# Gated-graph phase: the order in which the sync engine issues the transposes of starting states and of normalised rows

A Trainium2 kernel in raw Bass, reviewed for correctness before it was run.

## The reference

~~~python
import numpy as np
import jax
import jax.numpy as jnp
def _softmax(x, axis=-1):
    return jax.nn.softmax(x, axis=axis)
def _gelu(x):
    return jax.nn.gelu(x, approximate=True)
def _silu(x):
    return jax.nn.silu(x)
def _sigmoid(x):
    return jax.nn.sigmoid(x)
def _layernorm(x, axis=-1, eps=1e-05):
    m = jnp.mean(x, axis=axis, keepdims=True)
    v = jnp.var(x, axis=axis, keepdims=True)
    return (x - m) / jnp.sqrt(v + eps)
def _scatter_add(tgt, idx, src, axis=0):
    return tgt.at[idx].add(src)
def _segment_sum(src, seg, n):
    return jax.ops.segment_sum(src, seg, n)
kernel_name = 'mk_adj_ffn_d2_adj_r2_3c74ca'
def setup_inputs(seed: int=0):
    np.random.seed(seed)
    _w = jnp.asarray
    def _rec_inputs():
        import jax
        import jax.numpy as jnp
        _gk = jax.random.key(seed)
        x = -0.0002928 + 1 * jax.random.normal(jax.random.fold_in(_gk, 1), (128, 64, 128), jnp.float32)
        _a = jax.random.bernoulli(jax.random.fold_in(_gk, 2), 0.125, (128, 64, 64))
        adj = _a.astype(jnp.int32)
        _nm = jnp.ones((128, 64), dtype=bool)
        nodemask = jnp.where(_nm, 1.0, 0.0).astype(jnp.float32)
        return (x, adj, nodemask)
    x, adj, nodemask = _rec_inputs()
    def _L0_gnn_setup():
        import jax, jax.numpy as jnp
        import numpy as np
        OUT = 128
        NUM_LAYERS = 3
        def _gru_cell(inp, h, w_ih, w_hh, b_ih, b_hh):
            gi = inp @ w_ih.T + b_ih
            gh = h @ w_hh.T + b_hh
            i_r, i_z, i_n = jnp.split(gi, 3, axis=-1)
            h_r, h_z, h_n = jnp.split(gh, 3, axis=-1)
            r = jax.nn.sigmoid(i_r + h_r)
            z = jax.nn.sigmoid(i_z + h_z)
            n = jnp.tanh(i_n + r * h_n)
            return (1.0 - z) * n + z * h
        key = jax.random.key(seed)
        ks = jax.random.split(key, 8)
        B, N, D = (32, 256, 128)
        x = jax.random.normal(ks[0], (B, N, D), dtype=jnp.float32)
        adj = jax.random.randint(ks[1], (B, N, N), 0, 2, dtype=jnp.int32)
        s = 1.0 / np.sqrt(OUT)
        weight = jax.random.uniform(ks[2], (NUM_LAYERS, OUT, OUT), jnp.float32, -s, s)
        w_ih = jax.random.uniform(ks[3], (3 * OUT, OUT), jnp.float32, -s, s)
        w_hh = jax.random.uniform(ks[4], (3 * OUT, OUT), jnp.float32, -s, s)
        b_ih = jax.random.uniform(ks[5], (3 * OUT,), jnp.float32, -s, s)
        b_hh = jax.random.uniform(ks[6], (3 * OUT,), jnp.float32, -s, s)
        return {'x': x, 'adj': adj, 'weight': weight, 'w_ih': w_ih, 'w_hh': w_hh, 'b_ih': b_ih, 'b_hh': b_hh}
    _L0_gnn_all = _L0_gnn_setup()
    _L0_gnn_in = {k: v for k, v in _L0_gnn_all.items() if k in ('weight', 'w_ih', 'w_hh', 'b_ih', 'b_hh')}
    del _L0_gnn_all
    def _L0_ffn_setup():
        import jax, jax.numpy as jnp
        import numpy as np
        B, S, D, H, E, K = (8, 4096, 128, 512, 8, 2)
        key = jax.random.key(seed)
        ks = jax.random.split(key, 7)
        s_in = 1.0 / np.sqrt(D)
        s_hid = 1.0 / np.sqrt(H)
        return {'x': jax.random.normal(ks[0], (B, S, D), dtype=jnp.float32), 'Wg': jax.random.uniform(ks[1], (E, D), jnp.float32, -s_in, s_in), 'bg': jax.random.uniform(ks[2], (E,), jnp.float32, -s_in, s_in), 'W1': jax.random.uniform(ks[3], (E, H, D), jnp.float32, -s_in, s_in), 'b1': jax.random.uniform(ks[4], (E, H), jnp.float32, -s_in, s_in), 'W2': jax.random.uniform(ks[5], (E, D, H), jnp.float32, -s_hid, s_hid), 'b2': jax.random.uniform(ks[6], (E, D), jnp.float32, -s_hid, s_hid)}
    _L0_ffn_all = _L0_ffn_setup()
    _L0_ffn_in = {k: v for k, v in _L0_ffn_all.items() if k in ('Wg', 'bg', 'W1', 'b1', 'W2', 'b2')}
    del _L0_ffn_all
    def _L1_gnn_setup():
        import jax, jax.numpy as jnp
        import numpy as np
        D_MODEL = 128
        NUM_REL = 40
        def _direction(x, W, Wg, b, bg, adj, rel_ids):
            h = x @ W.T
            g = h @ Wg.T
            vals = (h[:, :, None, :] + b) * jax.nn.sigmoid(g[:, :, None, :] + bg)
            onehot = (adj[..., None] == rel_ids).astype(h.dtype)
            return jnp.einsum('bnmr,bmrd->bnd', onehot, vals)
        key = jax.random.key(seed)
        ks = jax.random.split(key, 16)
        B, N, d = (2, 256, D_MODEL)
        s = 0.02
        inp = {'node': jax.random.normal(ks[0], (B, N, d), dtype=jnp.float32), 'node_mask': jnp.ones((B, N), dtype=jnp.float32), 'adj_mat': jax.random.randint(ks[1], (B, N, N), 0, 41, dtype=jnp.int32), 'W_fwd': jax.random.normal(ks[2], (d, d), dtype=jnp.float32) * s, 'W_bwd': jax.random.normal(ks[3], (d, d), dtype=jnp.float32) * s, 'W_loop': jax.random.normal(ks[4], (d, d), dtype=jnp.float32) * s, 'Wg_fwd': jax.random.normal(ks[5], (d, d), dtype=jnp.float32) * s, 'Wg_bwd': jax.random.normal(ks[6], (d, d), dtype=jnp.float32) * s, 'Wg_loop': jax.random.normal(ks[7], (d, d), dtype=jnp.float32) * s, 'b_fwd': jax.random.normal(ks[8], (NUM_REL - 1, d), dtype=jnp.float32) * s, 'b_bwd': jax.random.normal(ks[9], (NUM_REL - 1, d), dtype=jnp.float32) * s, 'b_loop': jax.random.normal(ks[10], (1, d), dtype=jnp.float32) * s, 'bg_fwd': jax.random.normal(ks[11], (NUM_REL - 1, d), dtype=jnp.float32) * s, 'bg_bwd': jax.random.normal(ks[12], (NUM_REL - 1, d), dtype=jnp.float32) * s, 'bg_loop': jax.random.normal(ks[13], (1, d), dtype=jnp.float32) * s}
        return inp
    _L1_gnn_all = _L1_gnn_setup()
    _L1_gnn_in = {k: v for k, v in _L1_gnn_all.items() if k in ('W_fwd', 'W_bwd', 'W_loop', 'Wg_fwd', 'Wg_bwd', 'Wg_loop', 'b_fwd', 'b_bwd', 'b_loop', 'bg_fwd', 'bg_bwd', 'bg_loop')}
    del _L1_gnn_all
    def _L1_ffn_setup():
        import jax, jax.numpy as jnp
        import numpy as np
        TOP_K = 2
        LN_EPS = 1e-05
        key = jax.random.key(seed)
        ks = jax.random.split(key, 8)
        B, S, D, E, H = (16, 512, 128, 8, 512)
        x = jax.random.normal(ks[0], (B, S, D), dtype=jnp.float32)
        Wr = jax.random.normal(ks[1], (D, E), dtype=jnp.float32) * 0.1
        br = jnp.zeros((E,), dtype=jnp.float32)
        ln_g = jnp.ones((E, D), dtype=jnp.float32)
        ln_b = jnp.zeros((E, D), dtype=jnp.float32)
        W1 = jax.random.normal(ks[2], (E, D, H), dtype=jnp.float32) * (1.0 / np.sqrt(D))
        b1 = jnp.zeros((E, H), dtype=jnp.float32)
        W2 = jax.random.normal(ks[3], (E, H, D), dtype=jnp.float32) * (1.0 / np.sqrt(H))
        b2 = jnp.zeros((E, D), dtype=jnp.float32)
        return {'x': x, 'Wr': Wr, 'br': br, 'ln_g': ln_g, 'ln_b': ln_b, 'W1': W1, 'b1': b1, 'W2': W2, 'b2': b2}
    _L1_ffn_all = _L1_ffn_setup()
    _L1_ffn_in = {k: v for k, v in _L1_ffn_all.items() if k in ('Wr', 'br', 'ln_g', 'ln_b', 'W1', 'b1', 'W2', 'b2')}
    del _L1_ffn_all
    return {'x': x, 'adj': adj, 'nodemask': nodemask, 'L0_gnn_weight': _L0_gnn_in['weight'], 'L0_gnn_w_ih': _L0_gnn_in['w_ih'], 'L0_gnn_w_hh': _L0_gnn_in['w_hh'], 'L0_gnn_b_ih': _L0_gnn_in['b_ih'], 'L0_gnn_b_hh': _L0_gnn_in['b_hh'], 'L0_ffn_Wg': _L0_ffn_in['Wg'], 'L0_ffn_bg': _L0_ffn_in['bg'], 'L0_ffn_W1': _L0_ffn_in['W1'], 'L0_ffn_b1': _L0_ffn_in['b1'], 'L0_ffn_W2': _L0_ffn_in['W2'], 'L0_ffn_b2': _L0_ffn_in['b2'], 'L1_gnn_W_fwd': _L1_gnn_in['W_fwd'], 'L1_gnn_W_bwd': _L1_gnn_in['W_bwd'], 'L1_gnn_W_loop': _L1_gnn_in['W_loop'], 'L1_gnn_Wg_fwd': _L1_gnn_in['Wg_fwd'], 'L1_gnn_Wg_bwd': _L1_gnn_in['Wg_bwd'], 'L1_gnn_Wg_loop': _L1_gnn_in['Wg_loop'], 'L1_gnn_b_fwd': _L1_gnn_in['b_fwd'], 'L1_gnn_b_bwd': _L1_gnn_in['b_bwd'], 'L1_gnn_b_loop': _L1_gnn_in['b_loop'], 'L1_gnn_bg_fwd': _L1_gnn_in['bg_fwd'], 'L1_gnn_bg_bwd': _L1_gnn_in['bg_bwd'], 'L1_gnn_bg_loop': _L1_gnn_in['bg_loop'], 'L1_ffn_Wr': _L1_ffn_in['Wr'], 'L1_ffn_br': _L1_ffn_in['br'], 'L1_ffn_ln_g': _L1_ffn_in['ln_g'], 'L1_ffn_ln_b': _L1_ffn_in['ln_b'], 'L1_ffn_W1': _L1_ffn_in['W1'], 'L1_ffn_b1': _L1_ffn_in['b1'], 'L1_ffn_W2': _L1_ffn_in['W2'], 'L1_ffn_b2': _L1_ffn_in['b2']}
def reference(x, adj, nodemask, L0_gnn_weight, L0_gnn_w_ih, L0_gnn_w_hh, L0_gnn_b_ih, L0_gnn_b_hh, L0_ffn_Wg, L0_ffn_bg, L0_ffn_W1, L0_ffn_b1, L0_ffn_W2, L0_ffn_b2, L1_gnn_W_fwd, L1_gnn_W_bwd, L1_gnn_W_loop, L1_gnn_Wg_fwd, L1_gnn_Wg_bwd, L1_gnn_Wg_loop, L1_gnn_b_fwd, L1_gnn_b_bwd, L1_gnn_b_loop, L1_gnn_bg_fwd, L1_gnn_bg_bwd, L1_gnn_bg_loop, L1_ffn_Wr, L1_ffn_br, L1_ffn_ln_g, L1_ffn_ln_b, L1_ffn_W1, L1_ffn_b1, L1_ffn_W2, L1_ffn_b2):
    import jax
    import jax.numpy as jnp
    def _L0_gnn_ref(x, adj, weight, w_ih, w_hh, b_ih, b_hh):
        import jax, jax.numpy as jnp
        import numpy as np
        OUT = 128
        NUM_LAYERS = 3
        def _gru_cell(inp, h, w_ih, w_hh, b_ih, b_hh):
            gi = inp @ w_ih.T + b_ih
            gh = h @ w_hh.T + b_hh
            i_r, i_z, i_n = jnp.split(gi, 3, axis=-1)
            h_r, h_z, h_n = jnp.split(gh, 3, axis=-1)
            r = jax.nn.sigmoid(i_r + h_r)
            z = jax.nn.sigmoid(i_z + h_z)
            n = jnp.tanh(i_n + r * h_n)
            return (1.0 - z) * n + z * h
        A = (adj != 0).astype(x.dtype)
        h = x
        L = weight.shape[0]
        for i in range(L):
            m = jnp.einsum('bnd,de->bne', h, weight[i])
            aggr = jnp.einsum('bst,bsd->btd', A, m)
            h = _gru_cell(aggr, h, w_ih, w_hh, b_ih, b_hh)
        return h
    def _L0_ffn_ref(x, Wg, bg, W1, b1, W2, b2):
        import jax, jax.numpy as jnp
        import numpy as np
        B, S, D, H, E, K = (8, 4096, 128, 512, 8, 2)
        gate_scores = jnp.einsum('bsd,ed->bse', x, Wg) + bg
        topk_scores, topk_idx = jax.lax.top_k(gate_scores, K)
        topk_probs = jax.nn.softmax(topk_scores, axis=-1)
        combine = jnp.sum(topk_probs[..., None] * jax.nn.one_hot(topk_idx, E, dtype=x.dtype), axis=-2)
        out = jnp.zeros_like(x)
        for e in range(E):
            h = jax.nn.relu(jnp.einsum('bsd,hd->bsh', x, W1[e]) + b1[e])
            y = jnp.einsum('bsh,dh->bsd', h, W2[e]) + b2[e]
            out = out + combine[..., e:e + 1] * y
        return out
    def _L1_gnn_ref(node, node_mask, adj_mat, W_fwd, W_bwd, W_loop, Wg_fwd, Wg_bwd, Wg_loop, b_fwd, b_bwd, b_loop, bg_fwd, bg_bwd, bg_loop):
        import jax, jax.numpy as jnp
        import numpy as np
        D_MODEL = 128
        NUM_REL = 40
        def _direction(x, W, Wg, b, bg, adj, rel_ids):
            h = x @ W.T
            g = h @ Wg.T
            vals = (h[:, :, None, :] + b) * jax.nn.sigmoid(g[:, :, None, :] + bg)
            onehot = (adj[..., None] == rel_ids).astype(h.dtype)
            return jnp.einsum('bnmr,bmrd->bnd', onehot, vals)
        rels = jnp.arange(2, NUM_REL + 1, dtype=adj_mat.dtype)
        rel1 = jnp.array([1], dtype=adj_mat.dtype)
        adj_t = jnp.swapaxes(adj_mat, -1, -2)
        out = _direction(node, W_fwd, Wg_fwd, b_fwd, bg_fwd, adj_mat, rels)
        out = out + _direction(node, W_bwd, Wg_bwd, b_bwd, bg_bwd, adj_t, rels)
        out = out + _direction(node, W_loop, Wg_loop, b_loop, bg_loop, adj_t, rel1)
        return jax.nn.relu(out)
    def _L1_ffn_ref(x, Wr, br, ln_g, ln_b, W1, b1, W2, b2):
        import jax, jax.numpy as jnp
        import numpy as np
        TOP_K = 2
        LN_EPS = 1e-05
        B, S, D = x.shape
        N = B * S
        xt = x.reshape(N, D)
        logits = xt @ Wr + br
        probs = jax.nn.softmax(logits, axis=-1)
        top_p, top_idx = jax.lax.top_k(probs, TOP_K)
        weights = top_p / top_p.sum(axis=-1, keepdims=True)
        mu = xt.mean(axis=-1, keepdims=True)
        var = ((xt - mu) ** 2).mean(axis=-1, keepdims=True)
        xn = (xt - mu) * jax.lax.rsqrt(var + LN_EPS)
        xe = xn[None, :, :] * ln_g[:, None, :] + ln_b[:, None, :]
        h = jax.nn.gelu(jnp.einsum('end,edh->enh', xe, W1) + b1[:, None, :], approximate=False)
        y = jnp.einsum('enh,ehd->end', h, W2) + b2[:, None, :]
        y_tok = jnp.transpose(y, (1, 0, 2))
        sel = jnp.take_along_axis(y_tok, top_idx[:, :, None], axis=1)
        out = (weights[:, :, None] * sel).sum(axis=1)
        return out.reshape(B, S, D)
    x = x + _L0_gnn_ref(_layernorm(x, axis=-1), adj, L0_gnn_weight, L0_gnn_w_ih, L0_gnn_w_hh, L0_gnn_b_ih, L0_gnn_b_hh)
    x = x + _L0_ffn_ref(_layernorm(x, axis=-1), L0_ffn_Wg, L0_ffn_bg, L0_ffn_W1, L0_ffn_b1, L0_ffn_W2, L0_ffn_b2)
    x = x + _L1_gnn_ref(_layernorm(x, axis=-1), nodemask, adj, L1_gnn_W_fwd, L1_gnn_W_bwd, L1_gnn_W_loop, L1_gnn_Wg_fwd, L1_gnn_Wg_bwd, L1_gnn_Wg_loop, L1_gnn_b_fwd, L1_gnn_b_bwd, L1_gnn_b_loop, L1_gnn_bg_fwd, L1_gnn_bg_bwd, L1_gnn_bg_loop)
    x = x + _L1_ffn_ref(_layernorm(x, axis=-1), L1_ffn_Wr, L1_ffn_br, L1_ffn_ln_g, L1_ffn_ln_b, L1_ffn_W1, L1_ffn_b1, L1_ffn_W2, L1_ffn_b2)
    return x
_drawn_inputs = setup_inputs
def setup_inputs(seed=0):
    import zlib
    import numpy as np
    out = dict(_drawn_inputs(seed))
    spreads = {'L1_ffn_br': (0.0, 0.1),
     'L1_ffn_ln_g': (1.0, 0.2),
     'L1_ffn_ln_b': (0.0, 0.1),
     'L1_ffn_b1': (0.0, 0.1),
     'L1_ffn_b2': (0.0, 0.1)}
    factors = {'L1_gnn_Wg_loop': 2.772, 'L1_gnn_bg_loop': 4.938}
    for name, (base, spread) in spreads.items():
        noise = np.random.default_rng([zlib.crc32(name.encode()), seed]).standard_normal(out[name].shape)
        drawn = base * np.exp(spread * noise) if base else spread * noise
        out[name] = jnp.asarray(drawn.astype(out[name].dtype))
    for name, factor in factors.items():
        out[name] = (out[name] * factor).astype(out[name].dtype)
    return out
~~~

## The kernel before

This version passed the check below.

Parts that the change does not touch are left out, as marked.

~~~python
import math
from contextlib import ExitStack
import concourse.bass as bass
from concourse import mybir
F32 = mybir.dt.float32
F16 = mybir.dt.float16
I32 = mybir.dt.int32
ALU = mybir.AluOpType
ACT = mybir.ActivationFunctionType
AX_X = mybir.AxisListType.X
P = 128
NODES = 64
E = 8
HID = 512
CH = HID // P
LAYERS = 3
QUAD = 4
GT = 4
GW = GT * P
BLK = 512
HALF = BLK // 2
RING = 3
ROW = 2 * P + 8
EARLY = 5 * RING
CARRY = 4
RELS = 39
AS = 16.0
WS = 64.0
PS = AS * WS
EPS = 1e-5
BIG = 3.0e38
# ... lines 32 to 40 left out
def program(nc, ins, out):
    TOK = ins["x"].shape[0] * NODES
    NT = TOK // P
    NG = NT // GT
    FULL = (2 * TOK - E * (BLK - 1)) // BLK // RING * RING
    HALVES = (2 * TOK - FULL * BLK + E * (HALF - 1)) // HALF
    HALVES += -HALVES % (2 * RING)
    NBLK = FULL + HALVES // 2
# ... lines 49 to 51 left out
    with ExitStack() as ctx:
        def sb(name, shape, dt, c=ctx):
            return c.enter_context(nc.sbuf_tensor(name, shape, dt))
        CAP = TOK + BLK
        DUMP = E * CAP
        slots = [nc.dram_tensor(f"slots{m}", [DUMP + BLK, ROW // 2], I32).ap() for m in range(2)]
        kept = [nc.dram_tensor(f"kept{m}", [P, 2 * E * HID], F16).ap() for m in range(2)]
        second = nc.dram_tensor("second", [P, 2 * E * HID], F16).ap()
        results = [nc.dram_tensor(f"results{m}", [2 * TOK, P], F32).ap() for m in range(2)]
        X = sb("X", [P, NT, P], F32)
        ADJ = sb("ADJ", [P, NT, NODES], I32)
        MASK = sb("MASK", [P, NT, P], F16)
        W1 = sb("W1", [P, 2, E * HID], F16)
        W2 = sb("W2", [P, 2, E * CH * P], F16)
        EMPTY = W1[:, 0, 0:GT * ROW].rearrange("p (r c) -> p r c", r=GT)
        ROWS32 = sb("ROWS", [P, NT, ROW // 2], I32)
        ROWS = ROWS32[:, :, :].bitcast(F16)
# ... lines 69 to 76 left out
        WHH = sb("WHH", [P, 2, 3 * P], F16)
        WIH = sb("WIH", [P, LAYERS, 2, 3 * P], F16)
# ... lines 79 to 87 left out
        WREL = sb("WREL", [P, 3, 2, 2 * P], F16)
        WGATE = sb("WGATE", [P, 2, 2, E], F16)
        VT = sb("VT", [P, 112], F32)
# ... lines 91 to 93 left out
        S = sb("S", [P, NT, E], F32)
# ... lines 95 to 101 left out
        NV = C_B2 + 2 * E
        psum = ctx.enter_context(nc.psum_tensor("psum", [P, 8, 512], F32))
        banks = [psum[:, i, :] for i in range(8)]
        sent = [[ctx.enter_context(nc.semaphore(f"sent{m}_{part}")) for part in ("early", "late")] for m in range(2)]
        stored = [[ctx.enter_context(nc.semaphore(f"stored{m}_{j}")) for j in range(RING)] for m in range(2)]
# ... lines 107 to 113 left out
def phase(nc, *parts):
    had = list(nc.free_semaphores)
    with ExitStack() as keep:
        over = keep.enter_context(nc.semaphore("over"))
# ... lines 118 to 179 left out
def opening(nc, block, keep, over, ins, k):
    X, ADJ, MASK, ROWS, NG, NT, NBLK = (k[n] for n in ("X", "ADJ", "MASK", "ROWS", "NG", "NT", "NBLK"))
    banks, VT, ident, identf = k["banks"], k["VT"], k["ident"], k["identf"]
    W = (k["W1"], k["W2"])
    PARTS, WIDE, LOADS = 4, E * HID // 4, 4
    with ExitStack() as ctx:
        def sb(name, shape):
            return [ctx.enter_context(nc.sbuf_tensor(f"n_{name}{p}", shape, F32)) for p in range(2)]
        def one(name, shape, dt=F32):
            return ctx.enter_context(nc.sbuf_tensor("n_" + name, shape, dt))
        def sem(name):
            return keep.enter_context(nc.semaphore("n_" + name))
# ... lines 192 to 195 left out
        V = free[:, 0:P]
        SM = free[:, P:16 * P].rearrange("p (n d) -> p n d", d=P)
        ST = free[:, 16 * P:28 * P].rearrange("p (n d) -> p n d", d=P)
        prod = k["W2"][:, :, :].rearrange("p s n -> p (s n)").bitcast(F32)[:, 0:18 * P].rearrange("p (n d) -> p n d", n=6)
        EMPTY = k["EMPTY"]
# ... lines 201 to 209 left out
        NSMALL = 16 * 23
# ... lines 211 to 426 left out
class Route:
    def __init__(self, nc, ctx, keep, k, tag, T, room=None):
        def sb(name, shape, dt=F32):
            return ctx.enter_context(nc.sbuf_tensor(tag + "_" + name, shape, dt))
        def sem(name):
            return keep.enter_context(nc.semaphore(tag + "_" + name))
# ... lines 433 to 512 left out
class Blocks:
    def __init__(self, nc, ctx, keep, k, tag, room=None):
        def sb(name, shape):
            return ctx.enter_context(nc.sbuf_tensor(tag + "_" + name, shape, F32))
        N, M = max(EARLY, k["HALVES"]), k["NT"] * P // BLK
# ... lines 518 to 524 left out
        self.chain = keep.enter_context(nc.semaphore(tag + "_blocks"))
        self.links = 0
def whole_blocks(dve, k, B, more, op):
    link = linked(dve, B)
    M = k["NT"] * P // BLK
# ... lines 530 to 535 left out
def sum_up(dve, k, B):
    link = linked(dve, B)
    link(dve.tensor_tensor(B.cum[:, :, :], k["upto"][:, :, :],
                           B.full[:, :].rearrange("p (o e) -> p o e", o=1).to_broadcast([P, E, E]), ALU.mult))
    link(dve.tensor_reduce(B.upto[:, :], B.cum[:, :, :], AX_X, ALU.add))
def owners(dve, k, B, b0, n, size):
    link = linked(dve, B)
    past, row = B.past[:, 0:n, :], B.row[:, 0:n]
    link(dve.tensor_tensor(past, k["pages"][:, 0:n].rearrange("p (m o) -> p m o", o=1).to_broadcast([P, n, E]),
                           B.upto[:, :].rearrange("p (o e) -> p o e", o=1).to_broadcast([P, n, E]), ALU.is_ge))
    link(dve.tensor_reduce(row, past, AX_X, ALU.add))
    link(dve.tensor_scalar(row, row, float(E - 1), None, ALU.min))
    dve.tensor_copy(k["owner"][:, b0:b0 + n], row)
    each = BLK // size
    halves = 2 * min(b0, k["FULL"])
    marked = k["owned"][:, halves:halves + n * (2 // each)].rearrange("p (n h) -> p n h", h=2 // each)
    dve.tensor_scalar(marked, row.rearrange("p (n h) -> p n h", h=1).to_broadcast([P, n, 2 // each]),
                      -1.0, float(E), ALU.mult, ALU.add)
    link(dve.tensor_tensor(past, past, B.step[:, :].rearrange("p (o e) -> p o e", o=1).to_broadcast([P, n, E]), ALU.mult))
    link(dve.tensor_reduce(row, past, AX_X, ALU.add))
    link(dve.scalar_tensor_tensor(out=row, in0=k["pages"][:, 0:n], scalar=float(size), in1=row, op0=ALU.mult, op1=ALU.add))
def take(dve, k, B, n, out):
    link = linked(dve, B)
    link(dve.tensor_tensor(B.cut[:, :], B.upto[:, :], B.full[:, :], ALU.subtract))
    link(dve.tensor_scalar(B.cut[:, :], B.cut[:, :], float(n), None, ALU.min))
    link(dve.scalar_tensor_tensor(out=out, in0=B.upto[:, :], scalar=float(n), in1=B.cut[:, :],
                                  op0=ALU.min, op1=ALU.subtract))
def steps_past_taken(dve, k, B, size):
    link = linked(dve, B)
    taken = k["taken"]
    link(dve.tensor_scalar(B.step[:, :], B.full[:, :], -float(size), float(k["CAP"]), ALU.mult, ALU.add))
    link(dve.tensor_tensor(B.cut[:, 0:E - 1], taken[:, 1:E], taken[:, 0:E - 1], ALU.subtract))
    link(dve.scalar_tensor_tensor(out=B.step[:, 0:E - 1], in0=B.cut[:, 0:E - 1], scalar=float(BLK),
                                  in1=B.step[:, 0:E - 1], op0=ALU.mult, op1=ALU.add))
def early_table(dve, k, B, done):
    link = linked(dve, B)
    whole_blocks(dve, k, B, BLK, ALU.is_ge)
    sum_up(dve, k, B)
    link(dve.tensor_scalar(B.step[:, :], B.full[:, :], -float(BLK), float(k["CAP"]), ALU.mult, ALU.add))
    take(dve, k, B, EARLY, k["taken"][:, :])
    owners(dve, k, B, 0, EARLY, BLK)
    dve.tensor_copy(k["start_row"][:, 0:EARLY], B.row[:, 0:EARLY]).then_inc(done, 1)
def late_counts(dve, k, B, done):
    link = linked(dve, B)
    dve.tensor_copy(k["end_row"][:, :], k["base"][:, :]).then_inc(done, 1)
    whole_blocks(dve, k, B, BLK, ALU.is_ge)
    link(dve.tensor_tensor(B.full[:, :], B.full[:, :], k["taken"][:, :], ALU.subtract))
    steps_past_taken(dve, k, B, BLK)
    sum_up(dve, k, B)
def late_table(dve, k, B, done):
    link = linked(dve, B)
    taken, M = k["taken"], k["NT"] * P // BLK
    FULL, HALVES = k["FULL"], k["HALVES"]
    def rows_of(b0, n):
        link(dve.tensor_scalar(B.cut[:, 0:1], taken[:, 0:1], float(BLK), None, ALU.mult))
        return dve.tensor_scalar(k["start_row"][:, b0:b0 + n], B.row[:, 0:n], B.cut[:, 0:1], float(k["DUMP"]),
                                 ALU.add, ALU.min)
    owners(dve, k, B, EARLY, FULL - EARLY, BLK)
    link(rows_of(EARLY, FULL - EARLY))
    take(dve, k, B, FULL - EARLY, B.step[:, :])
    link(dve.tensor_tensor(taken[:, :], taken[:, :], B.step[:, :], ALU.add))
    link(dve.tensor_scalar(B.cut[:, :], taken[:, :], -2.0 * BLK, 2.0 * BLK, ALU.mult, ALU.add))
    link(dve.scalar_tensor_tensor(out=B.count[:, :], in0=B.count[:, :], scalar=2.0, in1=B.cut[:, :],
                                  op0=ALU.mult, op1=ALU.add))
    link(dve.tensor_tensor(B.reach[:, :, :], B.count[:, :].rearrange("p (e o) -> p e o", o=1).to_broadcast([P, E, M]),
                           k["marks"][:, :].rearrange("p (o m) -> p o m", o=1).to_broadcast([P, E, M]), ALU.is_gt))
    link(dve.tensor_reduce(B.full[:, :], B.reach[:, :, :], AX_X, ALU.add))
    steps_past_taken(dve, k, B, HALF)
    sum_up(dve, k, B)
    owners(dve, k, B, FULL, HALVES, HALF)
    rows_of(FULL, HALVES).then_inc(done, 1)
def gated_graph(nc, block, keep, over, ins, k, sent):
    X, MASK, ROWS, WHH, WIH, ADJ, S = (k[n] for n in ("X", "MASK", "ROWS", "WHH", "WIH", "ADJ", "S"))
    W2, VT, WGATE, NT = (k[n] for n in ("W2", "VT", "WGATE", "NT"))
    ident, gru_b, banks = k["ident"], k["gru_b"], k["banks"]
    QUADS = k["NG"] // QUAD
    PER = LAYERS * QUAD
    T = QUAD * GT
    LAST = PER * QUADS
    SEND0, SENDS = 9, 3
    PIECES = 8
    with ExitStack() as ctx:
        def sb(name, shape, dt):
            return ctx.enter_context(nc.sbuf_tensor(name, shape, dt))
        def sem(name):
            return keep.enter_context(nc.semaphore("a_" + name))
        four, two = range(QUAD), range(2)
        H = [sb(f"a_H{p}", [P, GW], F32) for p in four]
        hT_room = [sb(f"a_hT{p}", [P, 2, GW], F16) for p in range(QUAD + 1)]
        R, Z, Y = ([sb(f"a_{n}{j}", [P, GW], F32) for j in two] for n in ("R", "Z", "Y"))
        TT = [sb(f"a_TT{j}", [P, GW], F32) for j in two]
        tok = [sb(f"a_tok{p}", [P, 2, GT, P], F16) for p in four]
        agg = [sb(f"a_agg{j}", [P, 2, GW], F16) for j in two]
        norm = [sb(f"a_norm{j}", [P, GT, P], F32) for j in two]
        xT = [sb(f"a_xT{j}", [P, 2, GW], F16) for j in two]
        st, mv = ([sb(f"a_{n}{j}", [P, GT, w], F32) for j in two] for n, w in (("st", 6), ("mv", 2)))
        rstd = [sb(f"a_rstd{j}", [P, GT], F32) for j in two]
        most = sb("a_most", [P, PIECES], F32)
        above = sb("a_above", [P, PIECES], F16)
        begun, start_hi, start_lo = sem("begun"), sem("start_hi"), sem("start_lo")
        start_ps, tok_ps, tok_sb, end_ps, x_new = (sem(n) for n in ("start_ps", "tok_ps", "tok_sb", "end_ps", "x_new"))
        agg_ps, agg_hi, agg_lo, r_ps, z_ps, n_ps, hn_ps, r_sb, z_sb, y_sb = (
            sem(n) for n in ("agg_ps", "agg_hi", "agg_lo", "r_ps", "z_ps", "n_ps", "hn_ps", "r_sb", "z_sb", "y_sb"))
        t1, t2, n_sb, u_sb, zh_sb, h_new, h_hi, h_lo = (
            sem(n) for n in ("t1", "t2", "n_sb", "u_sb", "zh_sb", "h_new", "h_hi", "h_lo"))
        turned = [sem(f"turned{j}") for j in two]
        h_turned = [sem(f"h_turned{j}") for j in two]
        late_ps, late_sb = sem("late_ps"), sem("late_sb")
        lns = [sem(n) for n in ("stats", "aggr", "var", "rstd", "norm")]
        s_hi, s_lo, s_ps, score = (sem(n) for n in ("s_hi", "s_lo", "s_ps", "score"))
        ready, tabled, held = sem("ready"), sem("tabled"), sem("held")
        counted, flagged, total = sem("counted"), sem("flagged"), sem("total")
        second_kept = sem("second_kept")
        piece_in, piece_out = [sem(f"piece_in{j}") for j in four], [sem(f"piece_out{j}") for j in two]
        b_ps, gain_set, piece_hi, piece_lo, b_new = (sem(n) for n in ("b_ps", "gain_set", "piece_hi", "piece_lo", "b_new"))
        gain = sb("a_gain", [P, E], F32)
        spare = W2[:, :, :].rearrange("p s n -> p (s n)").bitcast(F32)
        n_q = 6 * T * E
        Q = Route(nc, ctx, keep, k, "q", T, spare[:, 0:n_q])
        B = Blocks(nc, ctx, keep, k, "q", spare[:, n_q:])
        raw = [spare[:, (4 + j) * HID:(5 + j) * HID] for j in four]
        cut = [sb(f"a_cut{j}", [P, 2, HID], F16)[:, :, :] for j in two]
        N_PIECE = 2 * E
        AG, TR, EB, SC = banks[0:4]
        TRh = TR[:, :].bitcast(F16).rearrange("p (s n) -> p s n", s=2)
        BR, BZ, BH, BN = banks[4:8]
        SB = [SC, EB]
        BIAS = SC[:, 256:256 + E * CH]
        FLAG = SC[:, 320:320 + PIECES]
        def hT(it, p):
            return hT_room[(QUAD * it + p) % (QUAD + 1)]
        def pieces_at(m):
            return [i for i in range(N_PIECE) if 1 + 2 * i // 3 == m]
        def steps(eng, step):
            for m in range(LAST):
                step(m, m // PER, m % PER // QUAD, m % QUAD)
        @block.sync
        def _(sp):
            def bring(i):
                e, j = i % E, i % 4
                src = ins["L1_ffn_W1"][e] if i < E else ins["L1_ffn_W2"][e].rearrange("(c p) d -> p c d", p=P)
                dst = raw[j] if i < E else raw[j].rearrange("p (c d) -> p c d", d=P)
                sp.dma_start(dst, src).then_inc(piece_in[j], 16)
            def keep(i):
                e = i % E
                sp.dma_start(k["kept"][i // E].rearrange("p (s n) -> p s n", s=2)[:, :, e * HID:(e + 1) * HID],
                             cut[i % 2]).then_inc(piece_out[i % 2], 16)
            def turn(g):
                sp.wait_ge(s_lo, g + 1)
                wait_from(sp, s_ps, g - 1)
                for q in range(GT):
                    sp.dma_start_transpose(xT[g % 2][:, :, q * P:(q + 1) * P], tile_of(ROWS, GT * g + q)[:, 0:2 * P])\
                        .then_inc(turned[g % 2], 16)
            def turn_start(g):
                it, p = g // QUAD, g % QUAD
                sp.wait_ge(end_ps, g - QUAD)
                for q in range(GT):
                    sp.dma_start_transpose(hT(it, p)[:, :, q * P:(q + 1) * P], tile_of(ROWS, GT * g + q)[:, 0:2 * P])\
                        .then_inc(h_turned[g % 2], 16)
            sp.dma_start(k["second"], W2[:, :, :].rearrange("p s n -> p (s n)")).then_inc(second_kept, 16)
            sp.wait_ge(second_kept, 16)
            for i in four:
                bring(i)
            for i in range(N_PIECE):
                sp.wait_ge(piece_lo, i + 1)
                keep(i)
                if i + 4 < N_PIECE:
                    if i < E:
                        sp.wait_ge(b_ps, i + 1)
                    bring(i + 4)
            turn_start(QUAD)
            for g in range(QUAD * (QUADS - 1)):
                if g % QUAD < QUAD - 1:
                    turn_start(g + QUAD + 1)
                elif g + QUAD + 1 < QUAD * QUADS:
                    last_start = g + QUAD + 1
                turn(g)
                if g % QUAD == QUAD - 1 and g + QUAD + 1 < QUAD * QUADS:
                    turn_start(last_start)
            for j in two:
                sp.wait_ge(piece_out[j], 16 * (N_PIECE // 2))
        @block.tensor
        def _(pe):
            def h_part(bank, n, it, p, c):
                return passes(pe, bank[:, :], lambda s: WHH[:, s, c * P:(c + 1) * P], lambda s: hT(it, p)[:, s, :],
                              True, c == 2)
            def agg_part(bank, l, j, c):
                return passes(pe, bank[:, :], lambda s: WIH[:, l, s, c * P:(c + 1) * P], lambda s: agg[j][:, s, :],
                              c == 2, True)
            def aggregate(m, it, l, p):
                wait_from(pe, agg_lo, m)
                if l:
                    pe.wait_ge(tok_sb, 2 * QUAD * it + QUAD * (l - 1) + p + 1)
                for q in range(GT):
                    t = GT * (QUAD * it + p) + q
                    for s in range(2):
                        h = tok[p][:, s, q, :] if l else tile_of(ROWS, t)[:, s * P:(s + 1) * P]
                        i = pe.matmul(AG[:, q * P:(q + 1) * P], h, tile_of(MASK, t),
                                      start=(q == 0 and s == 0), stop=(s == 1), skip_group_check=True)
                i.then_inc(agg_ps, 1)
            def turn_over(m, it, l, p):
                pe.wait_ge(h_lo, m - QUAD + 1)
                if l == 1 and p == 0:
                    pe.wait_ge(begun, (m // PER + 1) * QUAD)
                for s in range(2):
                    for q in range(GT):
                        i = pe.transpose(TRh[:, s, q * P:(q + 1) * P], hT(it, p)[:, s, q * P:(q + 1) * P], ident[:, :])
                i.then_inc(tok_ps, 1)
            def start(g):
                wait_from(pe, begun, g)
                for q in range(GT):
                    for s in range(2):
                        i = pe.matmul(TR[:, q * P:(q + 1) * P], tile_of(ROWS, GT * g + q)[:, s * P:(s + 1) * P],
                                      ident[:, :], start=(q == 0 and s == 0), stop=(s == 1), skip_group_check=True)
                i.then_inc(start_ps, 1)
            def end(it, p):
                pe.wait_ge(h_lo, PER * it + PER - QUAD + p + 1)
                wait_from(pe, x_new, QUAD * it + p)
                if p == 0:
                    wait_from(pe, score, QUAD * it)
                for q in range(GT):
                    for s in range(2):
                        i = pe.matmul(EB[:, q * P:(q + 1) * P], hT(it, p)[:, s, q * P:(q + 1) * P], ident[:, :],
                                      start=(q == 0 and s == 0), stop=(s == 1), skip_group_check=True)
                i.then_inc(end_ps, 1)
            def late_turn(p):
                g = QUAD * (QUADS - 1) + p
                pe.wait_ge(s_lo, g + 1)
                wait_from(pe, late_sb, p)
                for s in range(2):
                    for q in range(GT):
                        i = pe.transpose(TRh[:, s, q * P:(q + 1) * P],
                                         tile_of(ROWS, GT * g + q)[:, s * P:(s + 1) * P], ident[:, :])
                i.then_inc(late_ps, 1)
            def scores(g):
                if g < QUAD * (QUADS - 1):
                    pe.wait_ge(turned[g % 2], 64 * (g // 2 + 1))
                else:
                    pe.wait_ge(late_sb, g - QUAD * (QUADS - 1) + 1)
                wait_from(pe, score, g - 1)
                if g % QUAD == 0:
                    if g:
                        pe.wait_ge(Q.placed, g // QUAD)
                    else:
                        pe.wait_ge(b_new, 1)
                        pe.wait_ge(held, 1)
                if g % QUAD == 1:
                    pe.wait_ge(x_new, g + QUAD - 1)
                for q in range(GT):
                    i = passes(pe, SB[g % 2][:, q * E:(q + 1) * E], lambda s: xT[g % 2][:, s, q * P:(q + 1) * P],
                               lambda s: WGATE[:, 0, s, :], q == 0, True)
                i.then_inc(s_ps, 1)
            def router(it, s):
                if 4 <= s < 4 + QUAD:
                    scores(QUAD * it + s - 4)
                if s == SEND0:
                    rank(pe, k, Q, it, T, SC)
            def biases(m):
                for i in pieces_at(m):
                    if i >= E:
                        continue
                    pe.wait_ge(piece_in[i % 4], 16 * (i // 4 + 1))
                    for c in range(CH):
                        t = pe.matmul(BIAS[:, i * CH + c:i * CH + c + 1], raw[i % 4][:, c * P:(c + 1) * P],
                                      VT[:, k["C_LNB"] + i:k["C_LNB"] + i + 1], start=True, stop=True)
                    t.then_inc(b_ps, 1)
                if m == PIECES + 1:
                    pe.wait_ge(flagged, 1)
                    pe.matmul(FLAG, k["ones"][:, :], above[:, :], start=True, stop=True).then_inc(total, 1)
            def gates(n):
                return n // PER, n % PER // QUAD, n % QUAD
            def step(m, it, l, p):
                n = m - 1
                if m < LAST:
                    if l:
                        turn_over(m, it, l, p)
                    else:
                        if it:
                            end(it - 1, p)
                        start(QUAD * it + p)
                if n >= 0:
                    it1, l1, p1 = gates(n)
                    j1 = n % 2
                    if l1 == 0:
                        pe.wait_ge(begun, QUAD * it1 + p1 + 1)
                        if it1 == 0:
                            pe.wait_ge(start_lo, p1 + 1)
                        else:
                            g1 = QUAD * it1 + p1
                            pe.wait_ge(h_turned[g1 % 2], 64 * ((g1 - QUAD) // 2 + 1))
                    wait_from(pe, z_sb, n)
                    wait_from(pe, y_sb, n)
                    h_part(BZ, n, it1, p1, 1)
                    wait_from(pe, r_sb, n)
                    h_part(BR, n, it1, p1, 0)
                    pe.wait_ge(agg_lo, n + 1)
                    agg_part(BR, l1, j1, 0).then_inc(r_ps, 1)
                    wait_from(pe, t1, n)
                    h_part(BH, n, it1, p1, 2).then_inc(hn_ps, 1)
                if m < LAST:
                    aggregate(m, it, l, p)
                if n >= 0:
                    agg_part(BZ, l1, j1, 1).then_inc(z_ps, 1)
                if m < LAST and it:
                    router(it - 1, m % PER)
                elif m < LAST:
                    biases(m)
                if n >= 0:
                    wait_from(pe, t2, n)
                    agg_part(BN, l1, j1, 2).then_inc(n_ps, 1)
            steps(pe, step)
            step(LAST, None, None, None)
            for p in four:
                end(QUADS - 1, p)
            late = lambda p: scores(QUAD * (QUADS - 1) + p)
            late_turn(0)
            for p in four[1:]:
                late_turn(p)
                late(p - 1)
            late(QUAD - 1)
            router(QUADS - 1, SEND0)
        @block.scalar
        def _(act):
            def begin(g, p):
                act.wait_ge(start_ps, g + 1)
                act.activation(H[p][:, :], TR[:, :], ACT.Copy).then_inc(begun, 1)
                if g < QUAD:
                    act.wait_ge(begun, g + 1)
                    act.activation(hT(0, p)[:, 0, :], H[p][:, :], ACT.Copy).then_inc(start_hi, 1)
            def back(count, p):
                act.wait_ge(tok_ps, count)
                act.activation(tok[p][:, :, :, :].rearrange("p s q d -> p (s q d)"), flat(TRh),
                               ACT.Copy).then_inc(tok_sb, 1)
            def agg_high(m, p):
# ... lines 870 to 894 left out
            def late_turned(p):
                act.wait_ge(late_ps, p + 1)
                wait_from(act, s_ps, QUAD * (QUADS - 1) + p - 1)
                act.activation(flat(xT[p % 2][:, :, :]), flat(TRh), ACT.Copy).then_inc(late_sb, 1)
            def router(it, s):
# ... lines 900 to 936 left out
            h_his(LAST - 1)
            router(QUADS - 1, 2)
            router(QUADS - 1, 3)
            late_turned(0)
            router(QUADS - 1, 4)
            late_turned(1)
            router(QUADS - 1, 5)
            late_turned(2)
            late_turned(3)
            router(QUADS - 1, 8)
        @block.vector
        def _(dve):
# ... lines 949 to 951 left out
            def end(g):
                xg = flat(tiles_of(X, GT * g, GT))
                dve.wait_ge(end_ps, g + 1)
                dve.scalar_tensor_tensor(out=xg, in0=EB[:, :], scalar=1 / AS, in1=xg, op0=ALU.mult, op1=ALU.add)\
                    .then_inc(x_new, 1)
# ... lines 957 to 1025 left out
            def router(it, s):
# ... lines 1027 to 1042 left out
                if s == SEND0:
                    place(dve, k, Q, it, T * it, T, SC)
                if s == SEND0 + 1 and it == QUADS - 2:
                    dve.wait_ge(Q.placed, it + 1)
                    early_table(dve, k, B, tabled)
            def step(m, it, l, p):
# ... lines 1049 to 1052 left out
                if m >= 2:
                    state(m - 2)
                if it and l == 0:
                    end(QUAD * (it - 1) + p)
                agg_low(m, p)
                if l == 0 and it == 0:
                    begin(p, p)
                if m >= 1:
# ... lines 1061 to 1069 left out
            steps(dve, step)
            last = QUAD * (QUADS - 1)
            fresh(LAST - 2)
            inner(LAST - 1)
# ... lines 1074 to 1098 left out
            scores(last + 3)
            dve.wait_ge(score, QUAD * QUADS)
            first_choice(dve, k, Q, T * (QUADS - 1), T)
            second_choice(dve, k, Q, T)
            place(dve, k, Q, QUADS - 1, T * (QUADS - 1), T, SC)
        @block.gpsimd
        def _(pool):
# ... lines 1106 to 1114 left out
            def step(m, it, l, p):
                if it and l == 0:
                    norm_root(QUAD * (it - 1) + p)
                pool.wait_ge(z_sb, m + 1)
# ... lines 1119 to 1124 left out
            b, n = gone(LAST)
            for p in four:
                norm_root(QUAD * (QUADS - 1) + p)
                for i in range(n + 2 * p, n + 2 * p + 2):
                    pass_on(b, i)
            for i in range(n + 2 * QUAD, 2 * T):
                pass_on(b, i)
def experts(nc, block, keep, over, k, tag, func, b1_col, b2_col, m, sent, first):
    W1, W2, VT, owner, banks, identf = (k[n] for n in ("W1", "W2", "VT", "owner", "banks", "identf"))
    NBLK, NT, start_row, end_row, owned = (k[n] for n in ("NBLK", "NT", "start_row", "end_row", "owned"))
    FULL = k["FULL"]
    slots = k["slots"][m]
    x_rows = slots.bitcast(F16)
    N_EARLY, N_ALL = 2 * (NT - QUAD * GT), 2 * NT
    with ExitStack() as ctx:
        def sb(name, shape, dt):
            return ctx.enter_context(nc.sbuf_tensor("e" + tag + name, shape, dt))
        def sem(name):
            return keep.enter_context(nc.semaphore("e" + tag + name))
# ... lines 1144 to 1152 left out
        B = Blocks(nc, ctx, keep, k, "e" + tag, ys[0][:, :])
# ... lines 1154 to 1160 left out
        HB = banks[0:4]
        YT, YB = banks[4:6], banks[6:8]
        yT = [sb(f"yT{v}", [P, BLK], F32) for v in range(2)]
        LOOPS = (FULL // RING - 2) // 2
# ... lines 1165 to 1176 left out
        def parts(b):
            if isinstance(b, int) and b >= FULL:
                return [(2 * b - FULL + h, slice(h * HALF, (h + 1) * HALF)) for h in range(2)]
            return [(b, slice(0, BLK))]
        def half_rows(buf, h):
            return buf[:, :, :].rearrange("p s n -> p (s n)")[:, h * BLK:(h + 1) * BLK].rearrange("p (s n) -> p s n", s=2)
        def turned_rows(b, j, h):
            return half_rows(xT[j], h) if isinstance(b, int) and b >= FULL else xT[j][:, :, :]
        def loads_of(i):
            return 16 * (i + 1 if not isinstance(i, int) else i + 1 + max(0, i + 1 - FULL // RING))
        def owner_of(eng, at):
            return eng.value_load(owner[0:1, bass.ds(at, 1)], min_val=0, max_val=E - 1)
        last = lambda b: isinstance(b, int) and b == NBLK - 1
        @block.sync
        def _(sp):
# ... lines 1192 to 1218 left out
            for b in range(NBLK):
# ... lines 1220 to 1227 left out
                if b + RING < NBLK:
                    sp.wait_ge(h_ps, 4 * b + 4)
                    rows[b + RING] = load(b + RING)
                if 1 <= b and b + 2 < NBLK:
                    read_tags(b + 2, rows.pop(b + 2))
        @block.gpsimd
# ... lines 1234 to 1250 left out
        def _(pe):
# ... lines 1252 to 1261 left out
            def down_c(b, j, v, es, c):
# ... lines 1263 to 1265 left out
                for h, (e, (at, cols)) in enumerate(zip(es, parts(b))):
                    t = passes(pe, YT[v][:, cols], lambda s: W2[:, s, bass.ds(e * HID + c * P, P)],
                               lambda s: hs[j][:, s, c, cols], c == 0 and h == 0, c == CH - 1)
                if c == CH - 1:
                    t.then_inc(yT_ps, 1)
            def turn(b, v):
                pe.wait_ge(yT_sb, b + 1)
                wait_from(pe, y_sb, b - 1)
# ... lines 1274 to 1282 left out
            def step(b, j, i, v):
# ... lines 1284 to 1288 left out
                for c in range(CH):
                    if not last(b):
                        up_c(b + 1, j1, e, i1, c)
                    down_c(b, j, v, mine, c)
                    if c == 1 and not (isinstance(b, int) and b + 2 >= NBLK):
                        known[:] = [e, who(b + 2)]
                    elif c == 1:
                        known[:] = [e, None]
                if not isinstance(b, int) or b:
                    turn(b - 1, 1 - v)
            rounds(pe, step)
            turn(NBLK - 1, (NBLK - 1) % 2)
        @block.scalar
        def _(act):
# ... lines 1303 to 1322 left out
        def _(dve):
# ... lines 1324 to 1361 left out
            def step(b, j, i, v):
# ... lines 1363 to 1368 left out
                for c in range(CH):
                    if not last(b):
                        lo(b + 1, (j + 1) % RING, c)
                if m == 0 and isinstance(b, int) and b == RING - 1:
                    for h in range(2):
                        half = slice(h * NODES, (h + 1) * NODES)
# ... lines 1375 to 1389 left out
BATCH = 2
ROUTED = 4
EARLY_BATCH = 5
# ... lines 1393 to 1398 left out
def batch_at(s, late):
    n = s - late - ROUTED - BATCH + 1
    return (n // BATCH, late) if n >= 0 and n % BATCH == 0 and n // BATCH < 16 // BATCH else (None, None)
def relational(nc, block, keep, over, ins, k, sent):
    X, MASK, ADJ, ROWS, WREL, WGATE, S = (k[n] for n in ("X", "MASK", "ADJ", "ROWS", "WREL", "WGATE", "S"))
    ident, banks, NG, NT = k["ident"], k["banks"], k["NG"], k["NT"]
    with ExitStack() as ctx:
        def sb(name, shape, dt):
            return ctx.enter_context(nc.sbuf_tensor("c_" + name, shape, dt))
        def sem(name):
            return keep.enter_context(nc.semaphore("c_" + name))
        two = range(2)
        G = [sb(f"G{p}", [P, 2, GT, P], F32) for p in two]
# ... lines 1412 to 1424 left out
        T = BATCH * GT
        Q = Route(nc, ctx, keep, k, "v", T)
        B = Blocks(nc, ctx, keep, k, "v")
        back = sem("weights_back")
        AC, AT = sb("AC", [P, GT, P], F16), sb("AT", [P, GT, P], F16)
        HG = sb("HG", [P, GT, 2, 2, P], F32)
        BB = sb("BB", [P, 2, 2, P], F32)
        SUM = sb("SUM", [P, 2, 2, P], F32)
        SIG = sb("SIG", [P, 2, P], F32)
        VG = SIG
        VS = sb("VS", [P, 2, 2, P], F16)
        HOT = sb("HOT", [P, 2, P], F16)
        RV = sb("RV", [P, RELS], F32)
        relrows = nc.dram_tensor("relrows", [RELS, 4 * P], F32).ap()
# ... lines 1439 to 1460 left out
        SENDS = relational_sends(NG)
# ... lines 1462 to 1507 left out
        def _(pe):
# ... lines 1509 to 1516 left out
            def values(g, p):
                pe.wait_ge(a_sb, g + 1)
                for q in range(GT):
# ... lines 1520 to 1523 left out
                    for s in range(2):
                        pe.matmul(o, k["ones16"][0:1, :], k["relbias"][:, s, :], start=(q % 2 == 0 and s == 0),
                                  stop=False, skip_group_check=True)
                    i = passes(pe, o, lambda s: xT_a[p][:, s, q * P:(q + 1) * P], lambda s: WREL[:, 0, s, :],
# ... lines 1528 to 1530 left out
            def neighbours(g, p):
                pe.wait_ge(v_lo, g + 1)
                wait_from(pe, rel_sb, g - 1)
                for q in range(GT):
                    for s in range(2):
                        i = pe.matmul(RL[p][:, q * P:(q + 1) * P], tile_of(MASK, GT * g + q), vs[:, s, q, :],
                                      start=(q == 0 and s == 0), stop=True, skip_group_check=True)
                general(g, p)
                pe.matmul(GB[:, 0:E], ident[:, :], WGATE[:, 1, 0, :], start=True, stop=True)\
# ... lines 1540 to 1796 left out
def combine(nc, k):
    NG, X = k["NG"], k["X"]
    RG = 4
    with ExitStack() as ctx:
        def sem(name):
            return ctx.enter_context(nc.semaphore("d_" + name))
        G = [ctx.enter_context(nc.sbuf_tensor(f"d_G{p}", [P, 2, GT, P], F32)) for p in range(RG)]
# ... lines 1804 to 1813 left out
        def _(dve):
            def four(it):
                for p in range(RG):
                    g = RG * it + p
                    dve.wait_ge(fetched[p], 32 * (it + 1))
                    mix(dve, k, G[p], GT * g, half, full, g + 1)
            turns(dve, NG // RG, four)
        @block.scalar
        def _(act):
# ... lines 1823 to 1827 left out
_UNUSED = ("nodemask",)
def kernel(**inputs):
# ... lines 1830 to 1835 left out
    for name in inputs:
# ... lines 1837 to 1840 left out
        args[name] = nc.dram_tensor(f"in_{name}_dram", a.shape, _mybir.dt.from_np(a.dtype), kind="ExternalInput").ap()
    shape = inputs["x"].shape
    out = nc.dram_tensor("out_dram", shape, _mybir.dt.from_np(_np.dtype("float32")), kind="ExternalOutput").ap()
# ... lines 1844 to 1847 left out
~~~

## The change

The sync engine turns two kinds of rows with DMA transposes: the starting state of the next quad's groups into `hT`, and the freshly normalised rows of the current quad into `xT` for the scores. The change issues the starts of groups 1 to 3 of the next quad as soon as their `hT` slots are free. They no longer sit behind a `turn(g)` that waits for the normalisation, so the tensor engine gets its starting states earlier. The first group of the quad after that is still issued once the four `turn`s are out, and the loop is now written per quad, without the carried `last_start`.

~~~diff
--- before.py
+++ after.py
@@ -687,9 +687,9 @@
                     sp.dma_start_transpose(xT[g % 2][:, :, q * P:(q + 1) * P], tile_of(ROWS, GT * g + q)[:, 0:2 * P])\
                         .then_inc(turned[g % 2], 16)
             def turn_start(g):
                 it, p = g // QUAD, g % QUAD
-                sp.wait_ge(end_ps, g - QUAD)
+                wait_from(sp, end_ps, g - QUAD)
                 for q in range(GT):
                     sp.dma_start_transpose(hT(it, p)[:, :, q * P:(q + 1) * P], tile_of(ROWS, GT * g + q)[:, 0:2 * P])\
                         .then_inc(h_turned[g % 2], 16)
             sp.dma_start(k["second"], W2[:, :, :].rearrange("p s n -> p (s n)")).then_inc(second_kept, 16)
@@ -703,16 +703,15 @@
                     if i < E:
                         sp.wait_ge(b_ps, i + 1)
                     bring(i + 4)
             turn_start(QUAD)
-            for g in range(QUAD * (QUADS - 1)):
-                if g % QUAD < QUAD - 1:
-                    turn_start(g + QUAD + 1)
-                elif g + QUAD + 1 < QUAD * QUADS:
-                    last_start = g + QUAD + 1
-                turn(g)
-                if g % QUAD == QUAD - 1 and g + QUAD + 1 < QUAD * QUADS:
-                    turn_start(last_start)
+            for it in range(QUADS - 1):
+                for p in four[1:]:
+                    turn_start(QUAD * (it + 1) + p)
+                for p in four:
+                    turn(QUAD * it + p)
+                if it + 2 < QUADS:
+                    turn_start(QUAD * (it + 2))
             for j in two:
                 sp.wait_ge(piece_out[j], 16 * (N_PIECE // 2))
         @block.tensor
         def _(pe):
~~~

## The check

The check is the build for the chip, then a run in the instruction-level simulator with its race detector on. The run must end, and the outputs must be finite and agree with the reference within bounds. The ways it can end:

A. it passes
B. a data race: two accesses to the same memory (SBUF, PSUM or DRAM) that nothing orders, a PSUM bank conflict among them
C. a semaphore race: a wait that different increments can meet, or an increment or clear that is not ordered with a wait and can change what the wait sees
D. deadlock or hang: instructions wait on each other for ever, whether the build finds the cycle, the simulator stops, or the run times out
E. NaN or inf turns up in an output or on the way
F. wrong values: finite, but they differ from the reference by more than the check allows
G. a read of memory that was never written or still holds another tile's data, or an access out of bounds
H. the build refuses the kernel: no space, an operand or instruction that the hardware rules do not allow, or a check of the builder such as low-precision accumulation
I. the chip stops the program with an error

## The review, before the run

Sizes: TOK = 8192, NT = 64, NG = 16, QUADS = 4, PER = 12, LAST = 48.

**Coverage.** The old order is S4, S5, T0, S6, T1, S7, T2, T3, S8, and so on (S for `turn_start`, T for `turn`). The new order is S4; S5 S6 S7 T0..T3 S8; S9 S10 S11 T4..T7 S12; S13 S14 S15 T8..T11. Groups 4..15 and rows 0..11 each occur once. The totals of `h_turned` and `turned` are unchanged.

**The `wait_from` edit.** Only S4 has a count of 0, and a wait for 0 never blocked. Judging by its other uses, the helper skips counts that are not positive. Safe.

**`hT` slots.** S(g) writes `hT_room[g % 5]`, last used by group g-5. That group's final reader is its `end`, which makes `end_ps` g-4, exactly the count awaited. `end` itself follows `h_lo`, so the slot's writers are finished too. Safe.

**`xT` slots.** `turn(g)` still waits for `s_lo` g+1 and `s_ps` g-1, so `scores(g-2)` has read the slot and has passed its `turned` wait. Safe.

**ROWS.** S(g) reads the rows made in the opening. They are overwritten only after group g's `end`, far behind the PE's wait on `h_turned`. Safe.

**Deadlock.** S5, S6 and S7 need `end` at m = 12, 13 and 14; the PE needs their data at m = 14, 15 and 16. T0 now also stands behind `end_ps` 3 (m = 14), while `scores(0)` is at m = 16. S8 and S12 are needed only at m = 25 and 37. No cycle found.

**Transpose streams.** All transposes in the shown code are issued by SP, so there is still one transposing stream.

**`h_turned`, the place that deserves the least trust.** Groups of equal parity share a semaphore, and each start adds 4 × 16 = 64. The PE waits `pe.wait_ge(h_turned[g1 % 2], 64 * ((g1 - QUAD) // 2 + 1))`: 64 on `h_turned[0]` for group 4, then 128 for group 6. The wait for 64 means "group 4 has landed" only if every transpose of group 6 adds to the semaphore after the PE has passed it or after all of group 4's have landed.

What holds S6 back now is only `end_ps` 2. At m = 13 the PE runs `end(0, 1)`, which makes that 2, then `start(5)`, and only afterwards, for n = 12, the wait for 64 on `h_turned[0]`. The release of S6 therefore precedes the wait in PE order. SP never waits for S4's completion, so nothing orders S4's increments before S6's either. Two transposes of each would also make 64.

The same shape recurs: S7 is released by `end(0, 2)` at m = 14, ahead of group 5's wait for 64 on `h_turned[1]` in that step. S10 is released at m = 25, ahead of group 8's wait for 192. S11, S14 and S15 follow suit.

The old order closed this through `turn(0)`. Its `s_lo` 1 comes from normalisation work around step 14, which should follow gates that consumed the PE's products of n = 12 and hence its `h_turned` wait. Some of that code is not shown, but the old version passed.

Being on one queue does not help. The Trainium skill's page "DMA: Bandwidth & Descriptors" says completion is not FIFO per issuing engine, and that two DMAs in flight on one semaphore can satisfy a wait meant for the first. Two other SP semaphores shown (`turned`, `piece_in`) keep one batch outstanding per semaphore until its wait has passed.

In time, S4 is issued about a step or more before S6, so the values would very probably be right. The fault is one of ordering, which a race detector judges regardless of timing. If it instead drops the edge from S4 to the PE's read, the report would be a data race on `hT`.

Numerics, shapes and dtypes are untouched.

Chances: A 0.24, B 0.07, C 0.61, D 0.04, E 0.005, F 0.015, G 0.005, H 0.01, I 0.005.

Forecast: C

## The result

The version failed with a semaphore race.

~~~text
SemaphoreRace: SP (I-964) increments semaphore 168:a_h_turned0 from 64 to 80 and is not ordered after PE (I-1692)'s wait for it >= 64, which can be met by SP (I-954) (incremented it to 16), SP (I-955) (incremented it to 32), SP (I-956) (incremented it to 48), SP (I-957) (incremented it to 64) and also by SP (I-955) (incremented it to 32), SP (I-956) (incremented it to 48), SP (I-957) (incremented it to 64) and this update: on hardware the wait may pass after either.
~~~

## The repair

A later version passed the same check. Against the failing version:

~~~diff
--- before.py
+++ after.py
@@ -633,19 +633,19 @@
         most = sb("a_most", [P, PIECES], F32)
         above = sb("a_above", [P, PIECES], F16)
         begun, start_hi, start_lo = sem("begun"), sem("start_hi"), sem("start_lo")
         start_ps, tok_ps, tok_sb, end_ps, x_new = (sem(n) for n in ("start_ps", "tok_ps", "tok_sb", "end_ps", "x_new"))
         agg_ps, agg_hi, agg_lo, r_ps, z_ps, n_ps, hn_ps, r_sb, z_sb, y_sb = (
             sem(n) for n in ("agg_ps", "agg_hi", "agg_lo", "r_ps", "z_ps", "n_ps", "hn_ps", "r_sb", "z_sb", "y_sb"))
         t1, t2, n_sb, u_sb, zh_sb, h_new, h_hi, h_lo = (
             sem(n) for n in ("t1", "t2", "n_sb", "u_sb", "zh_sb", "h_new", "h_hi", "h_lo"))
         turned = [sem(f"turned{j}") for j in two]
-        h_turned = [sem(f"h_turned{j}") for j in two]
+        h_turned = [sem(f"h_turned{j}") for j in four]
         late_ps, late_sb = sem("late_ps"), sem("late_sb")
         lns = [sem(n) for n in ("stats", "aggr", "var", "rstd", "norm")]
         s_hi, s_lo, s_ps, score = (sem(n) for n in ("s_hi", "s_lo", "s_ps", "score"))
         ready, tabled, held = sem("ready"), sem("tabled"), sem("held")
         counted, flagged, total = sem("counted"), sem("flagged"), sem("total")
         second_kept = sem("second_kept")
         piece_in, piece_out = [sem(f"piece_in{j}") for j in four], [sem(f"piece_out{j}") for j in two]
         b_ps, gain_set, piece_hi, piece_lo, b_new = (sem(n) for n in ("b_ps", "gain_set", "piece_hi", "piece_lo", "b_new"))
         gain = sb("a_gain", [P, E], F32)
@@ -685,19 +685,19 @@
                 wait_from(sp, s_ps, g - 1)
                 for q in range(GT):
                     sp.dma_start_transpose(xT[g % 2][:, :, q * P:(q + 1) * P], tile_of(ROWS, GT * g + q)[:, 0:2 * P])\
                         .then_inc(turned[g % 2], 16)
             def turn_start(g):
                 it, p = g // QUAD, g % QUAD
                 wait_from(sp, end_ps, g - QUAD)
                 for q in range(GT):
                     sp.dma_start_transpose(hT(it, p)[:, :, q * P:(q + 1) * P], tile_of(ROWS, GT * g + q)[:, 0:2 * P])\
-                        .then_inc(h_turned[g % 2], 16)
+                        .then_inc(h_turned[g % QUAD], 16)
             sp.dma_start(k["second"], W2[:, :, :].rearrange("p s n -> p (s n)")).then_inc(second_kept, 16)
             sp.wait_ge(second_kept, 16)
             for i in four:
                 bring(i)
             for i in range(N_PIECE):
                 sp.wait_ge(piece_lo, i + 1)
                 keep(i)
                 if i + 4 < N_PIECE:
                     if i < E:
@@ -814,20 +814,19 @@
                         start(QUAD * it + p)
                 if n >= 0:
                     it1, l1, p1 = gates(n)
                     j1 = n % 2
                     if l1 == 0:
                         pe.wait_ge(begun, QUAD * it1 + p1 + 1)
                         if it1 == 0:
                             pe.wait_ge(start_lo, p1 + 1)
                         else:
-                            g1 = QUAD * it1 + p1
-                            pe.wait_ge(h_turned[g1 % 2], 64 * ((g1 - QUAD) // 2 + 1))
+                            pe.wait_ge(h_turned[p1], 64 * it1)
                     wait_from(pe, z_sb, n)
                     wait_from(pe, y_sb, n)
                     h_part(BZ, n, it1, p1, 1)
                     wait_from(pe, r_sb, n)
                     h_part(BR, n, it1, p1, 0)
                     pe.wait_ge(agg_lo, n + 1)
                     agg_part(BR, l1, j1, 0).then_inc(r_ps, 1)
                     wait_from(pe, t1, n)
                     h_part(BH, n, it1, p1, 2).then_inc(hn_ps, 1)
~~~

## Which parts matter

Each of these was run through the same check:

- only the part of the repair at lines 642 to 642 (from `h_turned = [sem(f"h_turned{j}") for j in two]`) of the failing version: failed with a semaphore race, as before
- only the part of the repair at lines 694 to 694 (from `.then_inc(h_turned[g % 2], 16)`) of the failing version: was refused by the build ("IndexError: list index out of range /   line 122, in phase: run(nc, block, keep, over, *args) /   line 672, in gated_graph: @block.sync")
- only the part of the repair at lines 823 to 824 (from `g1 = QUAD * it1 + p1`) of the failing version: was refused by the build ("IndexError: list index out of range /   line 716, in gated_graph: @block.tensor /   line 844, in _: steps(pe, step)")
- the repair without its part at lines 642 to 642 (from `h_turned = [sem(f"h_turned{j}") for j in two]`) of the failing version: was refused by the build ("IndexError: list index out of range /   line 122, in phase: run(nc, block, keep, over, *args) /   line 672, in gated_graph: @block.sync")
- the repair without its part at lines 694 to 694 (from `.then_inc(h_turned[g % 2], 16)`) of the failing version: failed with a semaphore race, as before
- the repair without its part at lines 823 to 824 (from `g1 = QUAD * it1 + p1`) of the failing version: deadlocked ("DeadlockException: Deadlock detected! / simulate(): machine quiescent with 26 timeline(s) still parked — deadlock: /   core 0 I-1800: parked on SemWait { wait: SyncWait { sync_type: semaphore, id: 168, ant_name: Some("a_h_turned0"), wait_mode: sem_ge_imm, wait_value: Some(128), wait_reg: None }, receive_overhead_ns: 12 }")

## Why

The fault is the new issue order on the sync engine together with semaphores shared by parity. `turn_start` ends in `.then_inc(h_turned[g % 2], 16)`, so groups 4 and 6 both count on `a_h_turned0`, each with 4 × 16 = 64. The tensor engine waits for `64 * ((g1 - QUAD) // 2 + 1)`, which is 64 for group 4.

That wait proves that group 4 has landed only if group 6 increments after the wait has passed or after group 4's transposes have completed. In the failing version SP issues starts 4, 5, 6 and 7 in a row. The wait in front of start 6 is `wait_from(sp, end_ps, g - QUAD)`, that is, for `end_ps` at 2.

In PE order, step m = 13 runs `end(it - 1, p)` for group 1, which brings `end_ps` to 2. Next it runs `start(5)`. Only then, for n = 12, does it reach the wait on `h_turned[0]` for 64. The release of start 6 therefore comes before that wait, and SP does not wait for group 4's transposes to complete before it issues start 6.

The message fits this count. I-954 to I-957 are the first four increments, group 4's transposes. I-964 takes the count "from 64 to 80", so it is the fifth increment, the first transpose of group 6. The gap from 957 to 964 fits one wait, four transposes of group 5 and one more wait. The tool's second way to reach 64 is three increments of group 4 and this one.

By the code, the same shape recurs for start 7 against group 5's wait, and for starts 10, 11, 14 and 15. The tool reported only the first.

The repair gives each group of a quad its own semaphore, with three parts:
- four semaphores instead of two;
- the increment on `h_turned[g % QUAD]`;
- the wait `pe.wait_ge(h_turned[p1], 64 * it1)`.

Group 4 now shares a semaphore with group 8. Start 8 needs `end_ps` 4, reached at m = 15, and PE passed group 4's wait at m = 13. For p from 1 to 3 the wait lies about ten steps before the release. This is a cure: the ambiguous increment is gone and every later one is ordered.

The runs show that all three parts are needed:
- Only the list: the same kind of race, because the extra semaphores go unused.
- Without the increment part: a race as before, since the increments still go by parity.
- Only the increment, only the wait, or everything but the list: refused with an IndexError.
- Without the wait part: a deadlock on `a_h_turned0` for 128, which is the old formula for group 6.

In that deadlock the waiter, PE at m = 15 (n = 14), comes before `scores(0)` at m = 16 in PE order. The next start to raise semaphore 0 is start 8, and in SP order it stands behind `turn(2)`. That turn waits for `s_ps` 1, which `scores(0)` produces. PE therefore waits for SP and SP for PE.

The edit from `sp.wait_ge` to `wait_from` in `turn_start` is not involved, and the repair keeps it. It also keeps the new issue order. The evidence does not settle by which chain the earlier order, with `turn(0)` ahead of start 6, kept the increment behind the wait. It shows only that the earlier version passed.

## On a chip

It could do harm: the Trainium skill's page "DMA: Bandwidth & Descriptors" says that completion is not FIFO per issuing engine, and that two DMAs in flight on one semaphore can let a wait pass before the first has landed, with stale data seen on trn2 in one test program. Here the tensor engine could then read part of `hT` for group 4 before its transpose had arrived. No run on a chip is shown, and since group 4's transposes are issued before group 6's, by the review's estimate about a step or more, it would probably be rare.

## The review in hindsight

The review forecast C, named the semaphore, both groups and the value 64, and the tool reported that pair. The deciding step was to look past the totals, which are unchanged, and ask what holds start 6 back: "What holds S6 back now is only `end_ps` 2." It then put `end(0, 1)` and the wait for 64 in PE order inside m = 13 and found the release ahead of the wait.

It gave "Two transposes of each would also make 64" as the mixture, where the tool names three of group 4 and one of group 6. Both are valid mixtures of the same race, so this is no real flaw. Its list of later pairs (starts 7, 10, 11, 14 and 15) follows from the code, though the tool stopped at the first.

Its account of why the earlier order was safe, through `s_lo` 1, was marked as partly inferred and remains so.

## What to carry to other kernels

When a change reorders DMAs that share a counting semaphore, check more than the totals: for each wait, find the next batch that adds to the same semaphore and prove that its release comes after the wait has passed or after the batch it counts has completed. A release that the waiting engine issues earlier in the same step is not such a proof, and neither is a common queue. If more batches may now be in flight, give each its own semaphore, and change the list, the increment index and the awaited count together.
